# A change to a kernel

A Trainium2 kernel in raw Bass. Each change is traced through the code before it is run; then its result is given, and at the end why.

## The inputs

The reference program's inputs, by name, type and shape:

~~~text
L0_attn_a_x: float32 [8, 512, 256]
L0_attn_a_Wq: float32 [256, 1024]
L0_attn_a_Wk: float32 [256, 2048]
L0_attn_a_Wv: float32 [256, 2048]
L0_attn_a_Wb: float32 [256, 16]
L0_attn_a_Wa: float32 [256, 8]
L0_attn_a_A_log: float32 [8]
L0_attn_a_dt_bias: float32 [8]
L0_attn_a_conv_q_w: float32 [1024, 1, 4]
L0_attn_a_conv_k_w: float32 [2048, 1, 4]
L0_attn_a_conv_v_w: float32 [2048, 1, 4]
L0_attn_a_Wg: float32 [256, 1024]
L0_attn_a_norm_w: float32 [128]
L0_attn_a_Wo: float32 [1024, 256]
L0_attn_b_Wq: float32 [256, 2048]
L0_attn_b_Wk: float32 [256, 512]
L0_attn_b_Wv: float32 [256, 512]
L0_attn_b_Wg: float32 [2048, 4]
L0_attn_b_Wd: float32 [512, 4]
L0_attn_b_Wo: float32 [2048, 256]
L0_ffn_W1: float32 [512, 256]
L0_ffn_b1: float32 [512]
L0_ffn_W2: float32 [512, 512]
L0_ffn_b2: float32 [512]
L0_ffn_W3: float32 [256, 512]
L0_ffn_b3: float32 [256]
~~~

## The kernel

This version passes the check below. Parts that the changes do not touch are left out, as marked.

~~~python
from contextlib import ExitStack
import numpy as np
import concourse.bass as bass
from concourse import mybir
ACT = mybir.ActivationFunctionType
ALU = mybir.AluOpType
F32 = mybir.dt.float32
F32R = mybir.dt.float32r
AX_X = mybir.AxisListType.X
P = 128
B, L, D = 8, 512, 256
KD = D // P
TT = L // P
H = 8
NJ = 2
C = 64
NC = L // C
CONV = 4
NAB = H * NJ + H
# ... lines 20 to 25 left out
LEVELS = (4, 5, 6)
SM = 1 << LEVELS[0]
NSM = NC * P // SM
CONSTS = {}
_at = 0
# ... lines 31 to 37 stand in the diff
def constants():
    m = np.zeros((P, NCONST), np.float32)
    def put(name, a):
        lo, hi = CONSTS[name]
        m[:a.shape[0], lo:hi] = a
    r, t = np.arange(P), np.arange(C)
    put("ident", np.eye(P))
    put("ones", np.ones((P, P)))
    twice = lambda a: np.tile(a, (2, 1))
    put("le_rep", twice(t[:, None] <= r[None, :] // NJ))
    put("gt_rep", twice(t[:, None] > r[None, :] // NJ))
    put("pick0", 2 * t[:, None] == r[None, :])
    put("pick1", 2 * t[:, None] + 1 == r[None, :])
    put("le", twice(t[:, None] <= t[None, :]))
# ... lines 52 to 63 stand in the diff
    tile = np.arange(TT)
    tails = (tile[:, None] > tile[None, :TT - 1]).astype(np.float32)
    put("tails", np.tile(tails.reshape(1, -1), (P, 1)))
    put("tail_count", np.tile((L - P * (tile + 1))[None, :], (P, 1)))
    put("pick_group", np.repeat(np.eye(HKV), P, axis=1))
    return m
class Chain:
    def __init__(self, eng, sem):
        self.eng, self.sem, self.n, self.base = eng, sem, 0, 0
    def link(self, ins):
        self.n += 1
        ins.then_inc(self.sem, 1)
        self.eng.wait_ge(self.sem, self.base + self.n)
    def mark(self, ins):
        self.n += 1
        ins.then_inc(self.sem, 1)
# ... lines 80 to 82 left out
def build_tables(nc, io, sems):
    BH = B * H
    with ExitStack() as ctx:
        def sb(name, shape, dtype=F32):
            return ctx.enter_context(nc.sbuf_tensor(name, shape, dtype))
        def ps(name, shape):
            return ctx.enter_context(nc.psum_tensor(name, shape, F32))
        const = sb("t_const", [P, NCONST])
        cc = {k: const[:, lo:hi] for k, (lo, hi) in CONSTS.items()}
# ... lines 92 to 110 left out
        tab = sb("t_tab", [P, BH, 5, NC])
# ... lines 112 to 183 left out
                            mm = nc.tensor.transpose(ps_x[:, k, m * P:(m + 1) * P], xn[:, m, k * P:(k + 1) * P], cc["ident"])
# ... lines 185 to 239 left out
        def _(dve):
# ... lines 241 to 245 left out
            with dve.Fori(0, B // 2) as pair:
                for par in (0, 1):
# ... lines 248 to 259 left out
                    for m in range(TT):
                        ins = V.tensor_scalar(xn[:, m, :], x[par][:, m, :], mv[:, m, 0:1], rstd[:, m:m + 1], ALU.subtract, ALU.mult)
# ... lines 262 to 297 left out
def delta_rule(nc, io, sems):
    with ExitStack() as ctx:
        def sb(name, shape, dtype=F32):
            return ctx.enter_context(nc.sbuf_tensor(name, shape, dtype))
        def ps(name, shape):
            return ctx.enter_context(nc.psum_tensor(name, shape, F32))
        def some(n, name, shape, dtype=F32):
            return [sb(f"{name}{i}", shape, dtype) for i in range(n)]
        HC = NC // 2
        QN = 4
        const = sb("g_const", [P, NCONST])
        cc = {k: const[:, lo:hi] for k, (lo, hi) in CONSTS.items()}
        levels = cc["levels"].rearrange("p (l n) -> p l n", l=len(LEVELS))
# ... lines 311 to 315 left out
        tab = some(2, "g_tab", [P, 5, NC])
        ctab = some(QN, "g_ctab", [P, 2, NC])
        conv = some(2, "g_conv", [P, L])
        kT = some(QN, "g_kT", [P, L, NJ])
        vT = sb("g_vT", [P, L, NJ])
        qT = sb("g_qT", [P, L])
        sq = sb("g_sq", [P, NC, P])
        sqq = sb("g_sqq", [P, TT, P])
        ss, rk2, rk, bk2, bk = (sb(f"g_{n}", [P, NC]) for n in ("ss", "rk2", "rk", "bk2", "bk"))
        ssq = sb("g_ssq", [P, TT])
        qden = some(QN, "g_qden", [P, TT])
        kend = some(QN, "g_kend", [P, NC, P])
# ... lines 328 to 335 stand in the diff
        rep = sb("g_rep", [P, 3, P], F32R)
        gsum = sb("g_gsum", [P, 2, NC, C], F32R)
# ... lines 338 to 340 left out
        S = some(2, "g_S", [P, P])
        R = sb("g_R", [P, P])
# ... lines 343 to 347 left out
        small = sb("g_small", [NSM, SM, SM])
        prod = sb("g_prod", [NSM, SM, SM])
# ... lines 350 to 356 stand in the diff
        s = sems
# ... lines 358 to 377 stand in the diff
        pairs = lambda t: t.rearrange("p (i e) n -> p i e n", e=2)
        def chunks_of(name):
            ap = io[name]
            return bass.AP(tensor=ap.tensor, offset=ap.offset, ap=[[P, P], [P * P + P, NC], [1, P]])
        def blocks_of(name):
# ... lines 383 to 390 stand in the diff
        def units(eng, turn):
            with eng.Fori(0, B // 2) as i:
# ... lines 393 to 398 left out
        def _(sp):
            sp.dma_start(const[:], io["consts"]).then_inc(s["d_const"], 16)
            sp.dma_start(norm_w[:], io["norm_w"]).then_inc(s["d_const"], 16)
            def store(u):
                sp.wait_ge(s["d_oT"], u + 1)
                sp.dma_start(io["oT_d"][bass.ds(u, 1)].rearrange("a p l -> p (a l)"), oT[:]).then_inc(s["d_store"], 16)
            def rows(b):
                for i, piece in enumerate((x_hi, x_lo)):
                    sp.dma_start(piece[:].rearrange("p k l -> p (k l)").bitcast(F32),
                                 io["xs_d"][bass.ds(b, 1), i:i + 1].rearrange("a i p n -> p (a i n)")).then_inc(s["d_x"], 16)
            def tables(u, par):
                sp.dma_start(tab[par][:].rearrange("p k c -> p (k c)"), io["tab_d"][:, bass.ds(u, 1), :].rearrange("p a k -> p (a k)")).then_inc(s[f"d_tab{par}"], 16)
# ... lines 411 to 414 left out
            def turn(u, q, pair, b, hp):
                par = q % 2
                store(u)
                sp.wait_ge(s["d_bv"], 2 * u + 2)
# ... lines 419 to 421 left out
                sp.wait_ge(s["d_L"], 2 * u + 4)
                sp.dma_start(chunks_of("lower_d"), Lm[par][:]).then_inc(s["d_Ls"], 16)
                sp.wait_ge(s["d_Ls"], 16 * u + 16)
                sp.dma_start(small[:], blocks_of("lower_d")).then_inc(s["d_D"], 16)
                if hp * QN + q == H - 1:
                    sp.wait_ge(s["d_proj"], NB * u + NB + 1)
                    rows(b + 1)
                sp.wait_ge(s["d_X"], u + 1)
                for i, name in enumerate(("low_d", "upp_d")):
# ... lines 431 to 439 stand in the diff
            tap_rows(0, 0)
            tables(0, 0)
            rows(0)
# ... lines 443 to 445 left out
            for name in ("low_d", "upp_d"):
                ap = io[name]
                zeros = bv[0][:].rearrange("p c n -> p (c n)")
                sp.dma_start(bass.AP(tensor=ap.tensor, offset=ap.offset, ap=[[NC * P, P], [1, NC * P]]), zeros).then_inc(s["d_blank"], 16)
                sp.dma_start(bass.AP(tensor=ap.tensor, offset=ap.offset + NC * P * P, ap=[[NC, P], [1, NC]]), zeros[:, 0:NC]).then_inc(s["d_blank"], 16)
# ... lines 451 to 460 left out
        def _(pe):
            M = nc.tensor
            ident = cc["ident"]
            def project(u, par, n, pieces=(0, 1)):
                terms = [(a[par], c, k) for k in range(KD) for a, c in ((w_hi, x_hi), (w_hi, x_lo), (w_lo, x_hi))]
                for i, (a, c, k) in enumerate(terms):
                    if k not in pieces:
                        continue
                    mm = M.matmul(BANK[n][:], a[:, k, n, :], c[:, k, :], start=(i == 0), stop=(i == len(terms) - 1))
                if KD - 1 in pieces:
                    mm.then_inc(s["d_proj"], 1)
            def transposes(bank, src, n, sem, ready=None):
                dst = by_chunk(bank)
                for c in range(n):
                    if ready and c == n - 1:
# ... lines 476 to 513 stand in the diff
            def spread_read(u):
                M.matmul(dmt_b[:], rep[:, 2, :], gsum[:, 0], start=True, stop=True).then_inc(s["d_dm"], 1)
            def spread_start(u):
                pe.wait_ge(s["d_exp"], 3 * u + 1)
                M.matmul(gam_b[:], rep[:, 0, :], gsum[:, 0], start=True, stop=True).then_inc(s["d_dm"], 1)
            def chain_ks(u, q, c):
                pe.wait_ge(s["d_S"], (NC - 1) * u + c)
                keys = kT[(q + 2) % QN][:].rearrange("p (c t) j -> p c (t j)", c=NC)
                M.matmul(chn[:, 0, :], keys[:, c, :], S[c % 2][:], start=True, stop=True).then_inc(s["d_ks"], 1)
# ... lines 523 to 529 stand in the diff
            def chain_s(u, q, c, made, ready=None):
                if c == 0:
                    pe.wait_ge(s["d_kend"], 2 * made - 1)
                    pe.wait_ge(s["d_qg"], made)
                    pe.wait_ge(s["d_at"], made)
                    pe.wait_ge(s["d_on"], u + 1)
                pe.wait_ge(s["d_us"], NC * u + c + 1)
                if c < NC - 1:
# ... lines 538 to 545 stand in the diff
                    mm.then_inc(s["d_o"], 1)
            def turn(u, q, pair, b, hp, own=True, inverse=True):
                par = q % 2
# ... lines 549 to 558 stand in the diff
                    for c in range(hf * HC, (hf + 1) * HC):
                        mm = M.matmul(dst[:, c, :], keys(kT[q])[:, c, :], qT[:, c * C:(c + 1) * C], start=True, stop=True)
# ... lines 561 to 564 left out
                chain_u(u, par, 0)
                if own:
                    pe.wait_ge(s["d_bv"], 2 * u + 1)
                    project(u, par, V0, (0,))
                chain_s(u, q, 0, made)
# ... lines 570 to 572 left out
                if own:
                    pe.wait_ge(s["d_bv"], 2 * u + 2)
# ... lines 575 to 605 left out
                chain_u(u, par, 4)
                if own:
                    pe.wait_ge(s["d_silu"], 5 * u + 6)
                    pe.wait_ge(s["d_kend"], 2 * u + 3)
                    pe.wait_ge(s["d_ksq"], 2 * u + 1)
                    read_out(0)
                chain_s(u, q, 4, made)
                if own:
                    read_out(1).then_inc(s["d_kq"], 1)
                if inverse:
# ... lines 616 to 693 stand in the diff
                mm.then_inc(s["d_ot"], 1)
            pe.wait_ge(s["d_const"], 32)
# ... lines 696 to 699 left out
            spread_start(0)
# ... lines 701 to 707 left out
            turn(UNITS + 1, 1, None, None, None, own=False, inverse=False)
        @block.scalar
        def _(act):
            A = nc.scalar.activation
            def silu(u, q, n):
                act.wait_ge(s["d_conv"], 5 * u + TURN[n] + 2)
                dst = {K0: kT[q][:, :, 0], K1: kT[q][:, :, 1], V0: vT[:, :, 0], V1: vT[:, :, 1], QB: qT[:]}[n]
                if n == K0:
                    act.wait_ge(s["d_o"], u + 1)
                A(dst, conv[TURN[n] % 2][:], ACT.Silu).then_inc(s["d_silu"], 1)
            def first_tap(u, par, n):
                act.wait_ge(s["d_silu"], 5 * u + TURN[n] + 1)
                act.wait_ge(s["d_proj"], NB * u + 1 + TURN[n] + 1)
                A(conv[TURN[n] % 2][:], BANK[n][:], ACT.Copy, scale=taps[par][:, n, CONV - 1:CONV]).then_inc(s["d_tap"], 1)
# ... lines 722 to 733 stand in the diff
            def decay_read(u, par):
                act.wait_ge(s["d_dm"], 3 * u + 2)
                A(dmt[par][:].rearrange("p c n -> p (c n)"), dmt_b[:], ACT.Exp).then_inc(s["d_exp"], 1)
            def decay_start(u, par):
                act.wait_ge(s["d_dm"], 3 * u + 3)
                A(gam[par][:], gam_b[:], ACT.Exp).then_inc(s["d_exp"], 1)
            def squares(u, hf):
                act.wait_ge(s["d_ktr"], 2 * u + 1 + hf)
                for c in range(hf * HC, (hf + 1) * HC):
                    ins = A(sq[:, c, :], by_chunk(ktr_b[hf])[:, c - hf * HC, :], ACT.Square, accum_out=ss[:, c:c + 1])
                ins.then_inc(s["d_ksq"], 1)
            def turn(u, q, pair=None, b=None, hp=None, own=True, inverse=True):
# ... lines 746 to 765 left out
                if own:
                    act.wait_ge(s["d_proj"], NB * u + 1 + NB)
                    act.wait_ge(s["d_oT"], u + 1)
                    A(gate[q][:], BANK[GB][:], ACT.Silu).then_inc(s["d_gate"], 1)
                copy_u(u, 5)
                if own:
# ... lines 772 to 781 stand in the diff
                    decay_start(u + 1, 1 - par)
                copy_u(u, 7)
                if own:
                    act.wait_ge(s["d_rk2"], u + 1)
                    A(rk[:], rk2[:], ACT.Sqrt).then_inc(s["d_rk"], 1)
# ... lines 787 to 794 stand in the diff
                    act.wait_ge(s["d_qtr"], u + 1)
                    for m in range(TT):
                        ins = A(sqq[:, m, :], by_chunk(qtr_b)[:, m, :], ACT.Square, accum_out=ssq[:, m:m + 1])
                    ins.then_inc(s["d_qsq"], 1)
                    act.wait_ge(s[f"d_w{1 - par}"], 16 * (pair + par) + 16)
                    first_tap(u + 1, 1 - par, K0)
                    A(tiny[:], tiny[:], ACT.Silu)
            act.wait_ge(s["d_wr"], 16)
            A(w_hi[0][:], w_raw[:], ACT.Copy).then_inc(s["d_whi"], 1)
# ... lines 804 to 813 left out
        def _(dve):
# ... lines 815 to 818 left out
            def convolve(u, par, n, first, last):
                y, x = conv[TURN[n] % 2], BANK[n]
                for k in range(first, last):
# ... lines 822 to 824 left out
                    else:
                        dve.wait_ge(ch.sem, ch.base + conv_link[0])
                    ins = V.scalar_tensor_tensor(out=y[:, k:L], in0=x[:, 0:L - k], scalar=tap, in1=y[:, k:L], op0=ALU.mult, op1=ALU.add)
                    if k < CONV - 1:
                        conv_link[0] = ch.mark(ins)
# ... lines 830 to 857 stand in the diff
                                       op0=ALU.mult, op1=ALU.add).then_inc(s["d_R"], 1)
            def chain_S(u, q, c):
                dve.wait_ge(s["d_ds"], (NC - 1) * u + c + 1)
                if c == 0:
                    ins = V.tensor_copy(S[1][:], chn[:, 2, :])
                else:
                    ins = V.scalar_tensor_tensor(out=S[(c + 1) % 2][:], in0=S[c % 2][:], scalar=ctab[(q + 2) % QN][:, 1, c:c + 1], in1=chn[:, 2, :],
                                                 op0=ALU.mult, op1=ALU.add)
                ins.then_inc(s["d_S"], 1)
            def lower(u, par, hf):
# ... lines 868 to 875 stand in the diff
            def turn(u, q, pair=None, b=None, hp=None, own=True, inverse=True, base=None):
                ch.turn(u * PER + PRE if base is None else base)
# ... lines 878 to 917 left out
                    convolve(u, par, V1, 1, 2)
                chain_R(u, q, 5)
# ... lines 920 to 969 stand in the diff
                                       op0=ALU.mult, op1=ALU.mult).then_inc(s["d_oT"], 1)
                if own:
                    dve.wait_ge(s["d_qsq"], u + 2)
                    V.tensor_scalar(qden[q][:], ssq[:], NORM_GUARD, P * LN_EPS, ALU.max, ALU.mult)
                if own and PER != ch.n:
                    raise ValueError(f"links of one turn: {ch.n}")
            for t in (oT, *kT, *kend, *bv, *U):
                V.memset(t[:], 0.0)
# ... lines 978 to 983 stand in the diff
            convolve(0, 0, K0, 1, 2)
            units(dve, turn)
            turn(UNITS, 0, own=False)
            turn(UNITS + 1, 1, own=False, inverse=False, base=UNITS * PER + PRE + LAST)
        @block.gpsimd
        def _(pool):
            G = nc.gpsimd
            ch = Chain(pool, s["d_sub"])
            STEPS = 2 * (SM - 2) + 2
            def sums(u, pair, par):
                pool.wait_ge(s[f"d_tab{par}"], 16 * pair + 16)
                g = tab[par][:, 4, :].unsqueeze(2).to_broadcast([P, NC, C])
                G.tensor_tensor(gsum[:, 0], g, cc["le"].unsqueeze(1).to_broadcast([P, NC, C]), ALU.mult)
                G.tensor_tensor(gsum[:, 1], g, cc["gt"].unsqueeze(1).to_broadcast([P, NC, C]), ALU.mult).then_inc(s["d_gm"], 1)
# ... lines 998 to 1005 left out
            def substitute(u):
# ... lines 1007 to 1014 left out
                ch.link(G.tensor_tensor(prod[:], small[:], block_of("below"), ALU.mult))
                G.tensor_tensor(inv[:, 0], prod[:], block_of("unit"), ALU.add)
                G.tensor_tensor(inv[:, 1], prod[:].rearrange("p i j -> p j i"), block_of("unit"), ALU.add).then_inc(s["d_X"], 1)
            def turn(u, q, pair, b, hp):
# ... lines 1019 to 1022 left out
                G.tensor_tensor(dmt[par][:], dmt[par][:], cc["reach"].unsqueeze(1).to_broadcast([P, NC, C]), ALU.mult).then_inc(s["d_dp"], 1)
# ... lines 1024 to 1027 left out
                G.tensor_tensor(dm[:], dm[:], bc(bk2[:]), ALU.mult).then_inc(s["d_dp"], 1)
# ... lines 1029 to 1035 left out
                G.tensor_tensor(own_half(qg[par]), span(qT), span(gam[par]), ALU.mult).then_inc(s["d_qg"], 1)
# ... lines 1037 to 1051 left out
            sums(0, 0, 0)
            units(pool, turn)
# ... lines 1054 to 1060 stand in the diff
        def sb(name, shape, dtype=F32):
            return ctx.enter_context(nc.sbuf_tensor(f"{p}_{name}", shape, dtype))
        def ps(name, shape):
            return ctx.enter_context(nc.psum_tensor(f"{p}_{name}", shape, F32))
# ... lines 1065 to 1067 left out
        ident = sb("ident", [P, P])
# ... lines 1069 to 1089 left out
        rows = lambda ap: ap.rearrange("a (m p) d -> p (a m) d", p=P)
# ... lines 1091 to 1104 left out
        def _(sp):
            def load(b, par):
                sp.dma_start(x[par][:], rows(io[src][bass.ds(b, 1)])).then_inc(s[f"x{par}"], 16)
# ... lines 1108 to 1148 left out
        def _(pe):
            M = nc.tensor
# ... lines 1151 to 1215 left out
        def _(act):
            A = nc.scalar.activation
# ... lines 1218 to 1235 left out
            def second(b, n):
# ... lines 1237 to 1286 left out
        def _(dve):
# ... lines 1288 to 1291 left out
            def norm(b, par):
# ... lines 1293 to 1302 left out
                for m in range(TT):
                    ins = V.bn_aggr(mv[:, m, :], stats[:, m, :])
# ... lines 1305 to 1328 left out
            def turn(b, par, first, more):
                second = lambda n: low(b, n, h2_hi, h2_lo, "h2_hi", "h2_lo")
# ... lines 1331 to 1388 left out
def attention(nc, io, sems, src, dst):
    with ExitStack() as ctx:
        def sb(name, shape, dtype=F32):
            return ctx.enter_context(nc.sbuf_tensor(f"a_{name}", shape, dtype))
        def ps(name, shape):
            return ctx.enter_context(nc.psum_tensor(f"a_{name}", shape, F32))
# ... lines 1395 to 1398 left out
        cc = {k: const[:, lo:hi] for k, (lo, hi) in CONSTS.items()}
        ident = cc["ident"]
# ... lines 1401 to 1434 left out
        first = [0, L, 2 * L - P, 3 * L - 3 * P]
# ... lines 1436 to 1447 left out
        def _(sp):
            rows = lambda ap: ap.rearrange("a (m p) d -> p (a m) d", p=P)
# ... lines 1450 to 1508 left out
        def _(pe):
            M = nc.tensor
# ... lines 1511 to 1556 left out
            def turn_probs(t, g, fresh=False):
# ... lines 1558 to 1562 left out
                for k in range(TT):
                    bank, at = place[k]
# ... lines 1565 to 1568 left out
            def values(t, n, g, bp, fresh=False):
                j = G * t + g
                pe.wait_ge(s["pta"], 2 * j + 2)
                pe.wait_ge(s["ptv"], j + 1)
                if not fresh:
                    pe.wait_ge(s["oT"], j)
                at = slice(n * P, (n + 1) * P)
                for k in range(TT):
                    mm = M.matmul(out[:, k * P:L], v[bp][:, k, at], pt[g % 2][:, first[k]:first[k] + L - k * P], start=(k == 0), stop=(k == TT - 1))
                mm.then_inc(s["pv"], 1)
# ... lines 1579 to 1845 left out
                V.tensor_tensor(q_lo[g % 2][:], pa[:], q_hi[g % 2][:], ALU.subtract).then_inc(s["qT"], 1)
            def key(t, tp_):
                dve.wait_ge(s["k_hi"], t + 1)
                V.tensor_tensor(k_lo[tp_][:], pa[:], k_hi[tp_][:], ALU.subtract).then_inc(s["kT"], 1)
# ... lines 1850 to 1997 left out
                Gp.tensor_tensor(dg[:], cc["ident"].unsqueeze(1).to_broadcast([P, TAIL, P]), fl[:].unsqueeze(2).to_broadcast([P, TAIL, P]),
                                 ALU.mult).then_inc(s["dg"], 1)
# ... lines 2000 to 2079 left out
~~~

## The check

Each version is built for the chip and then run in the instruction-level simulator with its race detector on. The run must end, and the outputs must be finite and agree with the reference within bounds. A version can fail by a data race, a semaphore race, a deadlock, NaN or inf, wrong values, a read of memory that it has not written, or a refusal by the build. The simulator fills memory that was never written with NaN and refuses most reads of bytes that still belong to an earlier tile. The race detector takes semaphore waits and drains, with what follows from them, as order. Queue order serves between TensorE's matmuls and transposes, except in the row-tile case below; on another engine it does not order a compute instruction's write after an earlier compute instruction's read, whatever the distance. It also counts as data races, when nothing orders them, two engines on one PSUM bank and 32-partition quadrant, reads included; two matmuls from different row tiles of one tiling mode into one bank and quadrant; and two Pool instructions in which different Q7 cores both read or both write the same 16 partitions, the cores being counted from each operand's start partition. A wait on an engine's compute instruction covers its earlier compute instructions. Most reads of SBUF or PSUM bytes last written under another tensor's name are refused, padding included.

## Change 1, to the kernel above

~~~diff
--- before.py
+++ after.py
@@ -31,7 +31,7 @@
 for _name, _width in (("ident", P), ("ones", P), ("le_rep", P), ("gt_rep", P), ("pick0", P), ("pick1", P),
                       ("le", C), ("gt", C), ("reach", C), ("levels", len(LEVELS) * C), ("causal", P),
                       ("tails", TT * (TT - 1)), ("tail_count", TT), ("pick_group", HKV * P),
-                      ("below", SM * SM), ("unit", SM * SM)):
+                      ("below", SM * SM), ("unit", SM * SM), ("first", SM)):
     CONSTS[_name] = (_at, _at + _width)
     _at += _width
 NCONST = _at
@@ -52,12 +52,13 @@
     put("gt", twice(t[:, None] > t[None, :]))
     put("reach", r[:, None] // NJ <= t[None, :])
     lev = np.zeros((P, len(LEVELS), C), np.float32)
-    lev[0:C, -1, :] = -1.0
+    lev[:, -1, :] = -1.0
     for i, l in enumerate(LEVELS[:-1]):
         s = 1 << l
         for at in range(0, P, 2 * s):
             lev[at:at + s, i, 0:s] = -1.0
     put("levels", lev.reshape(P, len(LEVELS) * C))
+    put("first", r[:, None] % (2 * SM) == np.arange(SM)[None, :])
     put("below", np.tile(-np.tril(np.ones((SM, SM)), -1).reshape(1, -1), (P, 1)))
     put("unit", np.tile(np.eye(SM).reshape(1, -1), (P, 1)))
     put("causal", np.where(r[None, :] <= r[:, None], 3.0e38, NEG))
@@ -328,8 +329,10 @@
         bv = some(2, "g_bv", [P, NC, P])
         U = some(2, "g_U", [P, NC, P])
         T = sb("g_T", [P, NC, P])
+        T2 = sb("g_T2", [P, HC, C])
         Lm = some(2, "g_L", [P, NC, P])
-        nu = sb("g_nu", [P, NC, C])
+        nu0, nu1 = sb("g_nu0", [P, NC, 2 * SM]), sb("g_nu1", [P, NC, 2 * SM])
+        nu2 = sb("g_nu2", [P, HC, C])
         dm = sb("g_dm", [P, NC, C])
         dmt = some(2, "g_dmt", [P, NC, C])
         gam = some(2, "g_gam", [P, L])
@@ -350,7 +353,7 @@
         inv = sb("g_inv", [NSM, 2, SM, SM])
         scrap = sb("g_scrap", [P, 32])
         tiny = sb("g_tiny", [P, 1])
-        lev = [ps(f"g_lev{i}", [P, HC, P]) for i in (0, 1)]
+        lev = ps("g_lev", [P, 2, HC, P])
         r = [ps(f"g_r{i}", [P, L]) for i in range(4)]
         chn = ps("g_chn", [P, TT, P])
         ob = ps("g_ob", [P, TT, P])
@@ -358,20 +361,18 @@
         UNITS = B * H
         BANK = {K0: r[0], K1: r[1], V0: r[2], QB: r[3], V1: r[2], GB: r[3]}
         TURN = {K0: 0, K1: 1, V0: 2, QB: 3, V1: 4, GB: 5}
-        ktr_b, vtr_b, gram_b = (r[0], r[1]), (r[2], r[3]), lev
+        ktr_b, vtr_b = (r[0], r[1]), (r[2], r[3])
         kq_b, qtr_b = r[0], r[1]
         dm_b, dmt_b, gam_b = r[3], r[2], r[3]
         def by_chunk(bank, n=P):
             return bank[:].rearrange("p (c n) -> p c n", n=n)
         def half(m, hf):
             return m[:, hf * HC:(hf + 1) * HC, :]
-        def blk(m, l, second):
-            size = 1 << l
-            return m.rearrange("p c (n k) -> p c n k", k=2 * size)[:, :, :, second * size:(second + 1) * size]
-        QUADS = (slice(0, C), slice(C, P))
-        BLOCKS = {l: [slice(i, i + (2 << l)) for i in range(0, P, 2 << l)] for l in LEVELS[:-1]}
-        def packed(m, l):
-            return m.rearrange("p c (n k) -> p c n k", k=1 << l)
+        def parity(m):
+            return m[:].rearrange("p (c e) n -> p e c n", e=2)
+        QUAD = [slice(i, i + 2 * SM) for i in range(0, P, 2 * SM)]
+        def home(i, c):
+            return i ^ 2 if c % 2 else i
         def own_half(m):
             ap = m[:, :, 0:C]
             return bass.AP(tensor=ap.tensor, offset=ap.offset, ap=[list(ap.ap[0]), [2 * P, NC // 2], [P + C, 2], [1, C]])
@@ -383,8 +384,6 @@
             ap = io[name]
             return bass.AP(tensor=ap.tensor, offset=ap.offset, ap=[[SM * P + SM, NSM], [P, SM], [1, SM]])
         NLV = len(LEVELS)
-        NL2 = 2 * NLV
-        NT2 = 2 * (NLV - 1)
         START = {"d_proj": 1, "d_conv": 1, "d_silu": 2, "d_gate": 2, "d_store": 1, "d_kend": 2, "d_qg": 1, "d_at": 1, "d_on": 1,
                  "d_oT": 1, "d_U": 1, "d_L": 2, "d_bv": 2, "d_qsq": 1, "d_o": 2, "d_TU": 1, "d_zero": 1}
         block = ctx.enter_context(nc.Block())
@@ -431,9 +430,12 @@
                     sp.dma_start(blocks_of(name), inv[:, i]).then_inc(s["d_XT"], 16)
                 sp.wait_ge(s["d_wlo"], u + 2)
                 weights(hp * QN + q + 2)
-                sp.wait_ge(s["d_un"], NL2 * u + NL2)
+                sp.wait_ge(s["d_un"], NLV * u + NLV - 1)
                 sp.wait_ge(s["d_XT"], 32 * u + 32)
-                sp.dma_start(T[:], chunks_of("low_d")).then_inc(s["d_TU"], 16)
+                rows_T = chunks_of("low_d").rearrange("p (c e) n -> p e c n", e=2)
+                sp.dma_start(parity(T)[:, 0], rows_T[:, 0]).then_inc(s["d_TU"], 16)
+                for to, of in ((slice(0, C), slice(C, P)), (slice(C, P), slice(0, C))):
+                    sp.dma_start(parity(T)[to, 1], rows_T[of, 1]).then_inc(s["d_TU"], 16)
                 sp.wait_ge(s["d_u"], NC * u + NC)
                 sp.dma_start(U[par][:], chunks_of("upp_d")).then_inc(s["d_TU"], 16)
             weights(0)
@@ -476,38 +478,63 @@
                         ready()
                     mm = M.transpose(dst[:, c, :], src(c), ident)
                 mm.then_inc(sem, 1)
-            def lev_nu(u, o, li, hf, own):
-                l = LEVELS[li]
-                for c in range(HC):
-                    if li == NLV - 1:
-                        mm = M.matmul(lev[hf][0:C, c, C:P], Lm[o][C:P, hf * HC + c, 0:C], U[o][C:P, hf * HC + c, C:P], start=True, stop=True)
-                        continue
-                    for r in BLOCKS[l]:
-                        mm = M.matmul(lev[hf][r, c, 0:1 << l], Lm[o][r, hf * HC + c, r], U[o][r, hf * HC + c, r.start + (1 << l):r.stop], start=True, stop=True)
+            def have_inverse(u, own):
+                pe.wait_ge(s["d_TU"], 64 * u + 1)
+                if own:
+                    pe.wait_ge(s["d_L"], 2 * u + 4)
+            def have_mask(u, li):
+                pe.wait_ge(s["d_nus"], NLV * u + li + 1)
+            def have_copy(u, li):
+                pe.wait_ge(s["d_Tc"], 2 * u + li + 1)
+            def have_U(u, li):
+                pe.wait_ge(s["d_U"], NLV * u + li + 2)
+            def nu_small(u, o):
+                for p in range(HC):
+                    for c in (2 * p, 2 * p + 1):
+                        for i, at_ in enumerate(QUAD):
+                            mm = M.matmul(lev[QUAD[home(i, c)], c % 2, p, 0:SM], Lm[o][at_, c, at_], U[o][at_, c, at_.start + SM:at_.stop], start=True, stop=True)
                 mm.then_inc(s["d_nu"], 1)
-            def have_inverse(u, own):
-                pe.wait_ge(s["d_TU"], 32 * u + 1)
-                if own:
-                    pe.wait_ge(s["d_L"], 2 * u + 4)
-            def have_copy(u, li, hf):
-                pe.wait_ge(s["d_Tc"], NT2 * u + 2 * (li - 1) + hf + 1)
-            def have_mask(u, li, hf):
-                pe.wait_ge(s["d_nus"], NL2 * u + 2 * li + hf + 1)
-            def lev_un(u, li, hf):
-                for c in range(HC):
-                    if li == NLV - 1:
-                        mm = M.matmul(lev[hf][0:C, c, 0:C], T[0:C, hf * HC + c, 0:C], nu[0:C, hf * HC + c, :], start=True, stop=True)
-                        continue
-                    l = LEVELS[li]
-                    for r in BLOCKS[l]:
-                        mm = M.matmul(lev[hf][r, c, 0:1 << l], T[r, hf * HC + c, r], nu[r, hf * HC + c, 0:1 << l], start=True, stop=True)
+            def un_small(u):
+                for p in range(HC):
+                    for c in (2 * p, 2 * p + 1):
+                        for i, at_ in enumerate(QUAD):
+                            h = QUAD[home(i, c)]
+                            M.matmul(lev[at_, c % 2, p, SM:2 * SM], T[h, c, at_], nu0[h, c, SM:2 * SM], start=True, stop=True)
+                for p in range(HC):
+                    for c in (2 * p, 2 * p + 1):
+                        for i in (0, 2):
+                            h = QUAD[home(i, c)]
+                            first = T[h, c, QUAD[i].start:QUAD[i].start + SM]
+                            mm = M.matmul(lev[h, 0, p, (2 + c % 2) * SM:(3 + c % 2) * SM], nu0[h, c, :], first, start=True, stop=True)
                 mm.then_inc(s["d_un"], 1)
-            def lev_T(u, o, li, hf):
-                pe.wait_ge(s["d_U"], NL2 * u + 1 + 2 * li + hf + 1)
-                for c in range(HC):
-                    rows = C if li == NLV - 2 and c else P
-                    mm = M.transpose(lev[hf][0:rows, c, 0:rows], U[o][0:rows, hf * HC + c, 0:rows], ident[0:rows, 0:rows])
-                mm.then_inc(s["d_T"], 1)
+            def nu_mid(u, o):
+                for p in range(HC):
+                    for c in (2 * p, 2 * p + 1):
+                        for i in (0, 2):
+                            a, d = QUAD[i], QUAD[i + 1]
+                            mm = M.matmul(lev[QUAD[home(i, c)], c % 2, p, 4 * SM:6 * SM], Lm[o][d, c, a], U[o][d, c, d], start=True, stop=True)
+                mm.then_inc(s["d_nu"], 1)
+            def un_mid(u):
+                for p in range(HC):
+                    for c in (2 * p, 2 * p + 1):
+                        for i in (0, 2):
+                            a, h = QUAD[i], QUAD[home(i, c)]
+                            mm = M.matmul(lev[a, c % 2, p, 6 * SM:8 * SM], T[h, c, a], nu1[h, c, :], start=True, stop=True)
+                mm.then_inc(s["d_un"], 1)
+            def nu_last(u, o):
+                for p in range(HC):
+                    for e in (0, 1):
+                        c, h = 2 * p + e, slice(e * C, (e + 1) * C)
+                        turned = M.matmul(lev[h, 0, p, 0:C], U[o][0:C, c, 0:C], ident[0:C, 0:C], start=True, stop=True)
+                        mm = M.matmul(lev[h, 1, p, C:P], Lm[o][C:P, c, 0:C], U[o][C:P, c, C:P], start=True, stop=True)
+                turned.then_inc(s["d_T"], 1)
+                mm.then_inc(s["d_nu"], 1)
+            def un_last(u):
+                for p in range(HC):
+                    for e in (0, 1):
+                        h = slice(e * C, (e + 1) * C)
+                        mm = M.matmul(lev[0:C, e, p, 0:C], T2[h, p, :], nu2[h, p, :], start=True, stop=True)
+                mm.then_inc(s["d_un"], 1)
             def spread_end(u):
                 pe.wait_ge(s["d_gm"], u + 1)
                 M.matmul(dm_b[:], rep[:, 1, :], gsum[:, 1], start=True, stop=True).then_inc(s["d_dm"], 1)
@@ -523,7 +550,7 @@
             def chain_u(u, par, c):
                 if c == 0:
                     pe.wait_ge(s["d_oT"], u + 1)
-                    pe.wait_ge(s["d_U"], NL2 * u + 1)
+                    pe.wait_ge(s["d_U"], NLV * u + 1)
                 else:
                     pe.wait_ge(s["d_R"], (NC - 1) * u + c)
                 M.matmul(chn[:, 1, :], U[par][:, c, :], bv[par][:, 0, :] if c == 0 else R[:], start=True, stop=True).then_inc(s["d_u"], 1)
@@ -538,8 +565,8 @@
                     M.matmul(chn[:, 2, :], kend[(q + 2) % QN][:, c, :], us[:], start=True, stop=True).then_inc(s["d_ds"], 1)
                 dst = ob[:, c // 2, :]
                 mm = M.matmul(dst, at[(q + 2) % QN][:, c, :], us[:], start=(c % 2 == 0), stop=False)
-                if ready:
-                    have_mask(u, *ready)
+                if ready is not None:
+                    have_mask(u, ready)
                 if c:
                     mm = M.matmul(dst, qg[q % 2][:, c, :], S[c % 2][:], start=False, stop=(c % 2 == 1))
                 if c == NC - 1:
@@ -549,10 +576,10 @@
                 o = 1 - par
                 made = u + 1 if inverse else u
                 keys = lambda x: x[:].rearrange("p (c t) j -> p c (t j)", c=NC)
-                def gram(hf):
-                    for c in range(HC):
-                        k = keys(kT[q])[:, hf * HC + c, :]
-                        mm = M.matmul(gram_b[hf][:, c, :], k, k, start=True, stop=True)
+                def gram(e):
+                    for p in range(HC):
+                        k = keys(kT[q])[:, 2 * p + e, :]
+                        mm = M.matmul(lev[:, e, p, :], k, k, start=True, stop=True)
                     mm.then_inc(s["d_gram"], 1)
                 def read_out(hf):
                     dst = by_chunk(kq_b, C)
@@ -616,78 +643,60 @@
                     have_inverse(u, own)
                 chain_ks(u, q, 5)
                 if inverse:
-                    lev_nu(u, o, 0, 0, own)
+                    nu_small(u, o)
                 chain_u(u, par, 5)
-                if inverse:
-                    lev_nu(u, o, 0, 1, own)
                 if own:
                     pe.wait_ge(s["d_gate"], u + 3)
                     spread_end(u + 1)
-                chain_s(u, q, 5, made, (0, 0) if inverse else None)
+                chain_s(u, q, 5, made, 0 if inverse else None)
                 if inverse:
-                    lev_un(u, 0, 0)
-                    have_mask(u, 0, 1)
+                    un_small(u)
                 chain_ks(u, q, 6)
-                if inverse:
-                    lev_un(u, 0, 1)
-                chain_u(u, par, 6)
                 if own:
                     pe.wait_ge(s["d_conv"], 5 * u + 6)
                     spread_read(u + 1)
                 if inverse:
-                    lev_T(u, o, 0, 0)
+                    have_U(u, 0)
+                    have_copy(u, 0)
+                chain_u(u, par, 6)
+                if inverse:
+                    nu_mid(u, o)
                 chain_s(u, q, 6, made)
+                if own:
+                    spread_start(u + 1)
                 if inverse:
-                    lev_T(u, o, 0, 1)
-                if own:
-                    have_copy(u, 1, 0)
-                    spread_start(u + 1)
-                elif inverse:
-                    have_copy(u, 1, 0)
-                if inverse:
-                    lev_nu(u, o, 1, 0, own)
-                    have_copy(u, 1, 1)
+                    have_mask(u, 1)
                 chain_ks(u, q, 7)
                 if inverse:
-                    lev_nu(u, o, 1, 1, own)
-                    have_mask(u, 1, 0)
+                    un_mid(u)
                 chain_u(u, par, 7)
-                if inverse:
-                    lev_un(u, 1, 0)
-                chain_s(u, q, 7, made, (1, 1) if inverse else None)
-                if inverse:
-                    lev_un(u, 1, 1)
                 if own:
                     pe.wait_ge(s["d_silu"], 5 * u + 7)
                     pe.wait_ge(s["d_exp"], 3 * u + 6)
                     transposes(vtr_b[0], lambda c: keys(vT)[:, c, :], HC, s["d_vtr"])
+                chain_s(u, q, 7, made)
+                if own:
+                    transposes(vtr_b[1], lambda c: keys(vT)[:, HC + c, :], HC, s["d_vtr"], lambda: have_U(u, 1))
+                elif inverse:
+                    have_U(u, 1)
                 if inverse:
-                    lev_T(u, o, 1, 0)
-                    lev_T(u, o, 1, 1)
-                if own:
-                    transposes(vtr_b[1], lambda c: keys(vT)[:, HC + c, :], HC, s["d_vtr"])
+                    nu_last(u, o)
+                if own:
                     pe.wait_ge(s["d_kend"], 2 * u + 4)
                     pe.wait_ge(s["d_ksq"], 2 * u + 2)
-                    transposes(qtr_b, lambda m: qT[:, m * P:(m + 1) * P], TT, s["d_qtr"], lambda: have_copy(u, 2, 1))
-                elif inverse:
-                    have_copy(u, 2, 1)
-                if inverse:
-                    lev_nu(u, o, 2, 0, own)
-                    lev_nu(u, o, 2, 1, own)
-                if own:
+                    transposes(qtr_b, lambda m: qT[:, m * P:(m + 1) * P], TT, s["d_qtr"])
                     if hp * QN + q == H - 1:
                         pe.wait_ge(s["d_x"], 32 * b + 64)
                     pe.wait_ge(s["d_wlo"], u + 2)
                     pe.wait_ge(s["d_at"], u + 2)
                     project(u + 1, 1 - par, K0, (0,))
-                    if inverse:
-                        have_mask(u, 2, 1)
+                if inverse:
+                    have_copy(u, 1)
+                    have_mask(u, 2)
+                if own:
                     project(u + 1, 1 - par, K0, (1,))
-                elif inverse:
-                    have_mask(u, 2, 1)
                 if inverse:
-                    lev_un(u, 2, 0)
-                    lev_un(u, 2, 1)
+                    un_last(u)
                 pe.wait_ge(s["d_on"], u + 2)
                 for m in range(TT):
                     mm = M.transpose(chn[:, m, :], on[:, m, :], ident)
@@ -722,12 +731,16 @@
             def copy_u(u, c):
                 act.wait_ge(s["d_u"], NC * u + c + 1)
                 A(us[:], chn[:, 1, :], ACT.Copy).then_inc(s["d_us"], 1)
-            def copy_T(u, li, hf):
-                act.wait_ge(s["d_T"], NT2 * u + 2 * li + hf + 1)
-                if li == NLV - 2:
-                    A(half(T, hf)[0:C, :, 0:C], lev[hf][0:C, :, 0:C], ACT.Copy).then_inc(s["d_Tc"], 1)
-                else:
-                    A(blk(half(T, hf), LEVELS[li], 0), blk(lev[hf][:], LEVELS[li], 0), ACT.Copy).then_inc(s["d_Tc"], 1)
+            def copy_small(u):
+                act.wait_ge(s["d_U0"], u + 1)
+                for q in (0, 2):
+                    ap = T[QUAD[q], :, QUAD[q].start:QUAD[q].start + SM]
+                    dst = bass.AP(tensor=ap.tensor, offset=ap.offset, ap=[list(ap.ap[0]), [2 * P, HC], [P + (C if q == 0 else -C), 2], [1, SM]])
+                    ins = A(dst, lev[QUAD[q], 0, :, 2 * SM:4 * SM].rearrange("p c (e n) -> p c e n", e=2), ACT.Copy)
+                ins.then_inc(s["d_Tc"], 1)
+            def copy_turned(u):
+                act.wait_ge(s["d_T"], u + 1)
+                A(T2[:], lev[:, 0, :, 0:C], ACT.Copy).then_inc(s["d_Tc"], 1)
             def decay_end(u):
                 act.wait_ge(s["d_dm"], 3 * u + 1)
                 A(dm[:].rearrange("p c n -> p (c n)"), dm_b[:], ACT.Exp).then_inc(s["d_exp"], 1)
@@ -772,10 +785,9 @@
                     silu(u, q, V1)
                     act.wait_ge(s["d_L"], 2 * u + 4)
                     decay_end(u + 1)
+                if inverse:
+                    copy_small(u)
                 copy_u(u, 6)
-                if inverse:
-                    copy_T(u, 0, 0)
-                    copy_T(u, 0, 1)
                 if own:
                     decay_read(u + 1, 1 - par)
                     act.wait_ge(s["d_qg"], u + 1)
@@ -787,8 +799,7 @@
                 act.wait_ge(s["d_o"], u + 3)
                 A(osq[:], ob[:], ACT.Square).then_inc(s["d_osq"], 1)
                 if inverse:
-                    copy_T(u, 1, 0)
-                    copy_T(u, 1, 1)
+                    copy_turned(u)
                 act.wait_ge(s["d_oden"], u + 1)
                 A(osd[:], oden[:], ACT.Sqrt).then_inc(s["d_osd"], 1)
                 if own:
@@ -830,28 +841,33 @@
                     else:
                         ins.then_inc(s["d_conv"], 1)
             conv_link = [0]
-            def lev_mask(u, li, hf):
-                l = LEVELS[li]
-                dve.wait_ge(s["d_nu"], NL2 * u + 2 * li + hf + 1)
-                if li < NLV - 1:
-                    n = 1 << l
-                    V.tensor_tensor(half(nu, hf)[:, :, 0:n], lev[hf][:, :, 0:n], levels[:, li, 0:n].unsqueeze(1).to_broadcast([P, HC, n]),
-                                    ALU.mult).then_inc(s["d_nus"], 1)
-                    return
-                mask = packed(levels[:, li, :].unsqueeze(1).to_broadcast([P, HC, C]), l)
-                V.tensor_tensor(packed(half(nu, hf), l), blk(lev[hf][:], l, 1), mask, ALU.mult).then_inc(s["d_nus"], 1)
-            def lev_add(u, o, li, hf):
-                l = LEVELS[li]
-                dst = blk(half(U[o], hf), l, 1)
-                dve.wait_ge(s["d_un"], NL2 * u + 2 * li + hf + 1)
-                if li < NLV - 1:
-                    for r in BLOCKS[l]:
-                        to = half(U[o], hf)[r, :, r.start + (1 << l):r.stop]
-                        ins = V.tensor_tensor(to, to, lev[hf][r, :, 0:1 << l], ALU.add)
-                    ins.then_inc(s["d_U"], 1)
-                    return
-                rows = C if li == NLV - 1 else P
-                V.tensor_tensor(dst[0:rows], dst[0:rows], packed(lev[hf][:, :, 0:C], l)[0:rows], ALU.add).then_inc(s["d_U"], 1)
+            def mask_small(u):
+                dve.wait_ge(s["d_nu"], NLV * u + 1)
+                V.tensor_tensor(parity(nu0)[:, :, :, SM:2 * SM], lev[:, :, :, 0:SM], levels[:, 0, 0:SM].unsqueeze(1).unsqueeze(1).to_broadcast([P, 2, HC, SM]),
+                                ALU.mult).then_inc(s["d_nus"], 1)
+            def mask_mid(u):
+                dve.wait_ge(s["d_nu"], NLV * u + 2)
+                V.tensor_tensor(parity(nu1), lev[:, :, :, 4 * SM:6 * SM], levels[:, 1, 0:2 * SM].unsqueeze(1).unsqueeze(1).to_broadcast([P, 2, HC, 2 * SM]),
+                                ALU.mult).then_inc(s["d_nus"], 1)
+            def mask_last(u):
+                dve.wait_ge(s["d_nu"], NLV * u + 3)
+                V.tensor_tensor(nu2[:], lev[:, 1, :, C:P], levels[:, 2, :].unsqueeze(1).to_broadcast([P, HC, C]), ALU.mult).then_inc(s["d_nus"], 1)
+            def add_small(u, o, quads, sem):
+                dve.wait_ge(s["d_un"], NLV * u + 1)
+                for i in quads:
+                    to = parity(U[o])[QUAD[i], :, :, QUAD[i].start + SM:QUAD[i].stop]
+                    ins = V.tensor_tensor(to, to, lev[QUAD[i], :, :, SM:2 * SM], ALU.add)
+                ins.then_inc(s[sem], 1)
+            def add_mid(u, o):
+                dve.wait_ge(s["d_un"], NLV * u + 2)
+                for i in (0, 2):
+                    to = parity(U[o])[QUAD[i], :, :, QUAD[i + 1]]
+                    ins = V.tensor_tensor(to, to, lev[QUAD[i], :, :, 6 * SM:8 * SM], ALU.add)
+                ins.then_inc(s["d_U"], 1)
+            def add_last(u, o):
+                dve.wait_ge(s["d_un"], NLV * u + 3)
+                to = parity(U[o])[0:C, :, :, C:P]
+                V.tensor_tensor(to, to, lev[0:C, :, :, 0:C], ALU.add).then_inc(s["d_U"], 1)
             def chain_R(u, q, c):
                 dve.wait_ge(s["d_ks"], (NC - 1) * u + c)
                 V.scalar_tensor_tensor(out=R[:], in0=chn[:, 0, :], scalar=ctab[(q + 2) % QN][:, 0, c:c + 1], in1=bv[q % 2][:, c, :],
@@ -868,8 +884,8 @@
                 if hf == 0:
                     dve.wait_ge(s["d_dp"], 2 * u + 2)
                 dve.wait_ge(s["d_gram"], 2 * u + 1 + hf)
-                V.tensor_tensor(half(Lm[par], hf).rearrange("p c (t j) -> p c t j", j=NJ), gram_b[hf][:].rearrange("p c (t j) -> p c t j", j=NJ),
-                                half(dm, hf).unsqueeze(3).to_broadcast([P, HC, C, NJ]), ALU.mult).then_inc(s["d_L"], 1)
+                V.tensor_tensor(parity(Lm[par])[:, hf].rearrange("p c (t j) -> p c t j", j=NJ), lev[:, hf].rearrange("p c (t j) -> p c t j", j=NJ),
+                                parity(dm)[:, hf].unsqueeze(3).to_broadcast([P, HC, C, NJ]), ALU.mult).then_inc(s["d_L"], 1)
             def end_keys(u, q, hf):
                 V.tensor_tensor(half(kend[q], hf), by_chunk(ktr_b[hf]), tab[q % 2][:, 3, hf * HC:(hf + 1) * HC].unsqueeze(2).to_broadcast([P, HC, P]),
                                 ALU.mult).then_inc(s["d_kend"], 1)
@@ -920,50 +936,49 @@
                 if own:
                     convolve(u, par, V1, 2, 3)
                 if inverse:
-                    lev_mask(u, 0, 0)
+                    mask_small(u)
                 if own:
                     convolve(u, par, V1, 3, 4)
                 chain_S(u, q, 5)
                 if inverse:
-                    lev_mask(u, 0, 1)
+                    add_small(u, o, (0, 2), "d_U0")
                 chain_R(u, q, 6)
                 if inverse:
-                    lev_add(u, o, 0, 0)
-                    lev_add(u, o, 0, 1)
+                    add_small(u, o, (1, 3), "d_U")
                 if own:
                     dve.wait_ge(s["d_kq"], u + 1)
                     dve.wait_ge(s["d_dp"], 2 * u + 1)
                     V.tensor_tensor(own_half(at[q]), pairs(by_chunk(kq_b, C)), pairs(dmt[par][:]), ALU.mult).then_inc(s["d_at"], 1)
+                if inverse:
+                    mask_mid(u)
                 chain_S(u, q, 6)
-                if inverse:
-                    lev_mask(u, 1, 0)
                 chain_R(u, q, 7)
                 if inverse:
-                    lev_mask(u, 1, 1)
-                    lev_add(u, o, 1, 0)
-                    lev_add(u, o, 1, 1)
+                    add_mid(u, o)
+                if own:
+                    dve.wait_ge(s["d_rk"], u + 1)
+                    ch.link(V.tensor_tensor(bk[:], rk[:], tab[par][:, 0, :], ALU.mult))
+                def values(hf):
+                    dve.wait_ge(s["d_vtr"], 2 * u + 1 + hf)
+                    V.tensor_tensor(half(bv[par], hf), by_chunk(vtr_b[hf]), bk[:, hf * HC:(hf + 1) * HC].unsqueeze(2).to_broadcast([P, HC, P]),
+                                    ALU.mult).then_inc(s["d_bv"], 1)
+                if own:
+                    values(0)
                 dve.wait_ge(s["d_osq"], u + 1)
                 ch.link(V.tensor_reduce(oss[:], osq[:], AX_X, ALU.add))
                 V.scalar_tensor_tensor(out=oden[:], in0=oss[:], scalar=1.0 / P, in1=qden[(q + 2) % QN][:], op0=ALU.mult, op1=ALU.add).then_inc(s["d_oden"], 1)
                 if own:
-                    dve.wait_ge(s["d_rk"], u + 1)
-                    ch.link(V.tensor_tensor(bk[:], rk[:], tab[par][:, 0, :], ALU.mult))
-                    for hf in (0, 1):
-                        dve.wait_ge(s["d_vtr"], 2 * u + 1 + hf)
-                        V.tensor_tensor(half(bv[par], hf), by_chunk(vtr_b[hf]), bk[:, hf * HC:(hf + 1) * HC].unsqueeze(2).to_broadcast([P, HC, P]),
-                                        ALU.mult).then_inc(s["d_bv"], 1)
+                    values(1)
+                if inverse:
+                    mask_last(u)
                 dve.wait_ge(s["d_osd"], u + 1)
                 ch.link(V.reciprocal(orec[:], osd[:]))
                 V.tensor_tensor(on[:], ob[:], orec[:].unsqueeze(2).to_broadcast([P, TT, P]), ALU.mult).then_inc(s["d_on"], 1)
-                if inverse:
-                    lev_mask(u, 2, 0)
-                    lev_mask(u, 2, 1)
                 if own:
                     dve.wait_ge(s[f"d_w{1 - par}"], 16 * (pair + par) + 16)
                     convolve(u + 1, 1 - par, K0, 1, 2)
                 if inverse:
-                    lev_add(u, o, 2, 0)
-                    lev_add(u, o, 2, 1)
+                    add_last(u, o)
                 dve.wait_ge(s["d_ot"], u + 1)
                 dve.wait_ge(s["d_store"], 16 * u + 17)
                 V.scalar_tensor_tensor(out=oT[:], in0=chn[:].rearrange("p m n -> p (m n)"), scalar=norm_w[:], in1=gate[(q + 2) % QN][:],
@@ -978,6 +993,7 @@
             V.memset(scrap[:, 31:32], 0.0).then_inc(s["d_zero2"], 1)
             dve.wait_ge(s["d_zero"], 1)
             dve.wait_ge(s["d_const"], 32)
+            V.tensor_copy(nu0[:, :, 0:SM], cc["first"].unsqueeze(1).to_broadcast([P, NC, SM]))
             V.tensor_copy(rep[:], const[:, CONSTS["ones"][0]:CONSTS["gt_rep"][1]].rearrange("p (n k) -> p n k", n=3)).then_inc(s["d_rep"], 1)
             ch.turn(0)
             dve.wait_ge(s["d_w0"], 16)
@@ -1054,7 +1070,7 @@
 D_SEMS = ["d_const", "d_zero", "d_zero2", "d_x", "d_w0", "d_w1", "d_wr", "d_whi", "d_wlo", "d_tab0", "d_tab1", "d_store", "d_blank", "d_Ls", "d_D", "d_X", "d_XT", "d_TU", "d_sub",
           "d_proj", "d_tap", "d_rep", "d_gm", "d_dm", "d_exp", "d_conv", "d_silu", "d_gate", "d_ktr", "d_ksq", "d_rk2", "d_rk",
           "d_qtr", "d_qsq", "d_vtr", "d_bv", "d_kq", "d_at", "d_gram", "d_L", "d_dp",
-          "d_kend", "d_qg", "d_nu", "d_nus", "d_un", "d_U", "d_T", "d_Tc",
+          "d_kend", "d_qg", "d_nu", "d_nus", "d_un", "d_U", "d_U0", "d_T", "d_Tc",
           "d_ks", "d_R", "d_u", "d_us", "d_ds", "d_S", "d_o", "d_osq", "d_oden", "d_osd", "d_on", "d_ot", "d_oT", "d_dve"]
 def feed_forward(nc, io, sems, p, src, dst, delta_out):
     with ExitStack() as ctx:
~~~

### Trace

1. The diff in order.
- `CONSTS` gains `first`, SM=16 columns; the last `levels` row becomes -1 on all partitions.
- `nu` becomes `nu0`, `nu1`, `nu2`; `T2` is new.
- `lev` becomes one PSUM tensor [P,2,HC,P]; `parity`, `QUAD` and `home` replace `blk`, `packed` and `BLOCKS`.
- SP: the wait before the T load becomes `NLV*u+NLV-1`; T comes in three DMAs, odd chunks with halves swapped.
- PE: new `nu_*`/`un_*` and waits; `d_U`, `d_nu`, `d_un` count 3 per turn, `d_Tc` 2, `d_T` 1, `d_TU` 64.
- `gram` and `lower` go by parity; the PE turn is reordered, with vtr and `spread_start` earlier.
- ACT: `copy_small`, `copy_turned`. DVE: new masks and adds, `values(0)` before the `oss` link, the `nu0` fill. `d_U0` is new.

2. Banks and legality. `lev` is 2·4·128·4 = 4096 bytes, two banks, bank e for chunk parity e in `gram`. With `r` (4), `chn`, `ob` the total is 8. Each matmul names one e, so one bank. DVE operands such as `lev[:, :, :, 0:SM]` have three free dims, as `own_half` has; the Trainium skill says trn2 can read several PSUM banks in one instruction. Each add has one PSUM and one SBUF input. SBUF grows by about 2 KiB; the total cannot be formed.

3. Data layout. Odd chunk, i=0: `home(0,1)`=2, so T rows 0:32 must lie on partitions 64:96. `parity(T)[to, 1]` with `of`=0:64 goes to 64:128, which matches. `copy_small`, q=0: even chunk column 0, odd chunk step `P + C` gives column 64, and partitions 0:32 of an odd chunk hold quad 2, whose `first` starts at 64. For q=2 the base is 64 and step P-64 lands on column 0. Consistent.

4. Algebra. `nu0` columns 0:16 are the identity on rows 0:16, columns 16:32 the masked nu. `nu0^T @ first` gives T1 in rows 0:16 and nu^T·T1 in rows 16:32, the transpose of the T1^T·nu added into U. So the copied half-block completes T for `un_mid`. `levels[:,1]` is -1 on quads 0 and 2 and 0 on 1 and 3; `home` keeps outputs on 0 and 2. `nu_last` forms U^T in `T2`, and `T2^T @ nu2` is U11·nu2, with -1 now on both halves since odd chunks sit at 64:128. Values hold.

5. Do different row tiles meet in one bank and quadrant? `nu_small` bank 1 quadrant j comes from row j^2; `un_small` bank 1 quadrant j from row `home`=j^2. The second `un_small` loop writes bank 0 quadrant h from row h, as `nu_small` does there. `nu_mid` is different: `Lm[o][d, c, a]` has row i+1 and writes bank 0 quadrant i, where `un_small` came from row i. Between them stands `have_U(u, 0)`, d_U ≥ 3u+2, from `add_small`, which waited d_un ≥ 3u+1. `un_mid` changes rows again after `have_mask(u, 1)`, which follows d_nu 3u+2. `nu_last` follows `have_U(u, 1)`; it and `un_last` use row 0 in bank 0 and row 64 in bank 1. The next `gram` comes after `chain_u(…,0)`, d_U ≥ 3(u+1)+1 = 3u+4, the `add_last` increment with the start of 1. Ordered throughout.

6. Do two engines share a bank quadrant? `copy_small` waits d_U0, raised on the last of quads 0 and 2, and reads bank 0 quads 0 and 2, while DVE may read quads 1 and 3. The skill has different quadrants of one bank run clean. `nu_mid` waits both d_U and d_Tc 2u+1, so `mask_mid`, reading all partitions, starts after `copy_small`. `copy_turned` reads bank 0 after the last `turned`, while the last `mm` writes bank 1 and `mask_last` reads bank 1; `un_last` waits for both.

7. Never-written reads? `mask_mid` reads quads 1 and 3, columns 64:96, which `nu_mid` does not write; `gram` of turn 0 filled both whole banks, so they are stale and finite, multiplied by 0. `nu0` columns 0:16 are filled after `d_const` and precede the `d_rep` and `d_nus` increments on DVE. At u=0, T is read before any load, now off its diagonal blocks for odd chunks; its initial fill is in left-out lines. The printed lines show neither a partial nor a whole fill, so this stays a residual risk.

8. SP, T and U. Is d_un 3u+2 enough to reload T? Later work uses `T2`, and the last T reader is `un_mid`, whose last matmul raises that count; `copy_small`'s write is covered by `have_copy(u, 0)`. Turn u adds 48+16 to d_TU, so `have_inverse` at 64u+1 needs every load of earlier turns, leaving no partial sum. SP reissues only after the next turn's un_mid, behind that wait. What holds back the next turn's `blocks_of` stores until the loads land is not traced here.

9. U hazards: `add_small` overwrites U cells that `nu_small` read; d_un covers that earlier PE work. `nu_mid` reads U[d,d] with quads 1 and 3 added, by d_U. `add_mid` and `add_last` touch blocks disjoint from earlier DVE writes.

10. Deadlock trace, middle turn. PE `nu_small` → DVE `mask_small`. `chain_s(5)` issues the d_ds matmul, then waits the mask, then `un_small`. DVE `chain_S 5`, `add_small(0,2)`, `chain_R 6` (PE has issued `chain_ks 6`), `add_small(1,3)`. ACT `copy_small` needs only d_U0 and precedes `copy_u 6`, which needs `chain_u 6`, after have_U and have_copy. Then `nu_mid`, `chain_s 6`, `spread_start` (decay_end ran earlier), `mask_mid`, `chain_S 6`, `chain_ks 7`, `un_mid`, `chain_R 7`, `chain_u 7`. vtr 0 waits d_exp 3u+6, which ACT gives before `copy_u 7`. DVE reaches `values(0)` after d_rk, which follows `copy_u 7`. vtr 1 needs `add_mid`, already passed; `mask_last` needs `nu_last`, next on PE. `copy_turned` precedes the oden wait and needs only `nu_last`. No cycle appears. In turn UNITS `elif inverse: have_U(u, 1)` keeps the wait.

11. Moved `values`: is bv overwritten while `chain_R 7` reads it? d_R → `chain_u 7` → `copy_u 7` → rk → d_rk closes that. The links per turn remain three in that stretch, so `PER` is kept. r[2] for vtr 0: dmt_b was read by `decay_read`, before d_exp 3u+6.

12. Weighing: the riskiest new access is `nu_mid`'s write from another row tile into quadrants just used, closed by `have_U(u, 0)` and `have_copy(u, 0)`. T's left-out initial fill and the untraced guard on low_d remain small doubts. The forecast is a pass.

Verdict before the run: it passes the check (chance of passing: 77 in 100).

### Result

The version passed the check. It also gave the right result on a Trainium2 chip.

## Why change 1 passed

A near version failed with a data race:

~~~text
RaceCondition: Single-core race (core 0)
READ(g_nu0) without proper synchronization with prior op WRITE(g_nu0) which is DVE instruction #197, but this READ is only synchronized with DVE instructions through #195.
Prior Instruction I-10613 : DVE TensorTensor wait:S[d_nu]>=R[DVE_tmp_10610] out=[dt.float32@g_nu0_set+16:[[256, 128], [32, 2], [64, 4], [1, 16]]] in=[dt.float32@g_lev_set:[[1024, 128], [128, 8], [1, 16]], dt.float32@g_const_set+960:[[2336, 128], [0, 2], [0, 4], [1, 16]]] op=AluOpType.mult  update:S[d_nus]++1
[cut]
~~~

From that version to this one:

~~~diff
--- before.py
+++ after.py
@@ -472,7 +472,9 @@
                 if KD - 1 in pieces:
                     mm.then_inc(s["d_proj"], 1)
-            def transposes(bank, src, n, sem):
+            def transposes(bank, src, n, sem, ready=None):
                 dst = by_chunk(bank)
                 for c in range(n):
+                    if ready and c == n - 1:
+                        ready()
                     mm = M.transpose(dst[:, c, :], src(c), ident)
                 mm.then_inc(sem, 1)
@@ -564,5 +566,5 @@
                 dst = ob[:, c // 2, :]
                 mm = M.matmul(dst, at[(q + 2) % QN][:, c, :], us[:], start=(c % 2 == 0), stop=False)
-                if ready:
+                if ready is not None:
                     have_mask(u, ready)
                 if c:
@@ -675,7 +677,8 @@
                 chain_s(u, q, 7, made)
                 if own:
-                    transposes(vtr_b[1], lambda c: keys(vT)[:, HC + c, :], HC, s["d_vtr"])
+                    transposes(vtr_b[1], lambda c: keys(vT)[:, HC + c, :], HC, s["d_vtr"], lambda: have_U(u, 1))
+                elif inverse:
+                    have_U(u, 1)
                 if inverse:
-                    have_U(u, 1)
                     nu_last(u, o)
                 if own:
~~~

The place most easily broken is the read of `nu0` by `un_small`. DVE writes columns 16:32 in `mask_small`, and PE's only wait for that result before `un_small` is the `have_mask(u, 0)` inside `chain_s(u, q, 5, made, 0 if inverse else None)`. The level index is now the number 0, so the test must be `if ready is not None:`. Then PE waits for `d_nus` at 3u+1, the increment `mask_small` raises, before `un_small` starts.

The near version kept `if ready:`. In Python 0 is false, so the wait vanished. The kernel before the change had the same test, protected by its argument `(0, 0)`, a non-empty tuple and therefore true.

The message fits. The prior write to `g_nu0` waits `d_nu`, reads `g_lev` and a 16-wide mask from `g_const`, and raises `d_nus`: that is `mask_small`, DVE #197, while the reader is ordered only through #195. The cut message does not name the reader; it is likely a `un_small` matmul, the first use of `nu0` on PE.

The rule comes from the check: a read on another engine needs a wait that covers the write. Of the three hunks between the versions, only the one with this test restores that wait.

The trace in hindsight. Step 10 carried the deciding point: "issues the d_ds matmul, then waits the mask, then `un_small`". It did not quote `if ready is not None:` or notice that the index 0 would defeat a truth test, so it reached the wait without the reason it holds. Step 12 put the greatest risk at `nu_mid`; the near run shows a more easily broken place.

The place of `gram` after `chain_u(…,0)` in step 5, the initial fill of T in step 7 and `PER` in step 11 rest on left-out lines; the guard on the `blocks_of` stores in step 8 was not traced. The simulator pass settles these doubts for the check: no unwritten read, race or link-count error arose. The separate chip run gave the right result.

To carry over. When a change turns an optional tuple argument into an index that may be 0, check every truth test on it, since a skipped test can silently drop the semaphore wait it guards.
